# Sparse-head top-k threshold search rebuilt as a merge of two half-width searches, with the GpSimd tile split reordered

A Trainium2 kernel in raw Bass, reviewed for correctness before it was run.

## The reference

~~~python
import numpy as np
import jax
import jax.numpy as jnp
def _softmax(x, axis=-1):
    return jax.nn.softmax(x, axis=axis)
def _gelu(x):
    return jax.nn.gelu(x, approximate=True)
def _silu(x):
    return jax.nn.silu(x)
def _sigmoid(x):
    return jax.nn.sigmoid(x)
def _layernorm(x, axis=-1, eps=1e-05):
    m = jnp.mean(x, axis=axis, keepdims=True)
    v = jnp.var(x, axis=axis, keepdims=True)
    return (x - m) / jnp.sqrt(v + eps)
def _scatter_add(tgt, idx, src, axis=0):
    return tgt.at[idx].add(src)
def _segment_sum(src, seg, n):
    return jax.ops.segment_sum(src, seg, n)
kernel_name = 'mk_recurrent_d1_jaxref_r2_96d178'
def setup_inputs(seed: int=0):
    np.random.seed(seed)
    _w = jnp.asarray
    def _L0_attn_setup():
        import jax, jax.numpy as jnp
        import numpy as np
        D_MODEL = 512
        HEAD_DIM = 128
        MEMORY_SIZE = 64
        SPARSITY_RATIO = 0.1
        NEG_INF = -1000000000.0
        def _full_attention(x, qkv_w, scale):
            qkv = x @ qkv_w
            q, k, v = jnp.split(qkv, 3, axis=-1)
            scores = jnp.einsum('bsh,bth->bst', q, k) * scale
            probs = jax.nn.softmax(scores, axis=-1)
            return probs @ v
        def _sparse_global_attention(x, qkv_w, scale):
            qkv = x @ qkv_w
            q, k, v = jnp.split(qkv, 3, axis=-1)
            scores = jnp.einsum('bsh,bth->bst', q, k) * scale
            seq_len = x.shape[1]
            k_sparse = max(1, int(seq_len * SPARSITY_RATIO))
            topk_vals, _ = jax.lax.top_k(scores, k_sparse)
            kth = topk_vals[..., -1:]
            masked = jnp.where(scores >= kth, scores, NEG_INF)
            probs = jax.nn.softmax(masked, axis=-1)
            return probs @ v
        def _memory_head(x, memory_bank, memory_proj_w, mem_out_w, mem_out_b):
            x_proj = x @ memory_proj_w
            mem_scores = jnp.einsum('bsh,mh->bsm', x_proj, memory_bank)
            mem_weights = jax.nn.softmax(mem_scores, axis=-1)
            retrieved = jnp.einsum('bsm,mh->bsh', mem_weights, memory_bank)
            combined = jnp.concatenate([x_proj, retrieved], axis=-1)
            return combined @ mem_out_w + mem_out_b
        def _prediction_head(x, pred_in_w, pred_in_b, pred1_w, pred1_b, pred2_w, pred2_b):
            h = x @ pred_in_w + pred_in_b
            h = h @ pred1_w + pred1_b
            h = jax.nn.gelu(h, approximate=False)
            return h @ pred2_w + pred2_b
        key = jax.random.key(seed)
        ks = jax.random.split(key, 16)
        s = lambda fan_in: 1.0 / np.sqrt(fan_in)
        inp = {'x': jax.random.normal(ks[0], (2, 2048, D_MODEL), dtype=jnp.float32), 'local_qkv_w': jax.random.uniform(ks[1], (D_MODEL, 3 * HEAD_DIM), minval=-s(D_MODEL), maxval=s(D_MODEL)), 'sparse_qkv_w': jax.random.uniform(ks[2], (D_MODEL, 3 * HEAD_DIM), minval=-s(D_MODEL), maxval=s(D_MODEL)), 'memory_bank': jax.random.normal(ks[3], (MEMORY_SIZE, HEAD_DIM), dtype=jnp.float32), 'memory_proj_w': jax.random.uniform(ks[4], (D_MODEL, HEAD_DIM), minval=-s(D_MODEL), maxval=s(D_MODEL)), 'mem_out_w': jax.random.uniform(ks[5], (2 * HEAD_DIM, HEAD_DIM), minval=-s(2 * HEAD_DIM), maxval=s(2 * HEAD_DIM)), 'mem_out_b': jax.random.uniform(ks[6], (HEAD_DIM,), minval=-s(2 * HEAD_DIM), maxval=s(2 * HEAD_DIM)), 'pred_in_w': jax.random.uniform(ks[7], (D_MODEL, HEAD_DIM), minval=-s(D_MODEL), maxval=s(D_MODEL)), 'pred_in_b': jax.random.uniform(ks[8], (HEAD_DIM,), minval=-s(D_MODEL), maxval=s(D_MODEL)), 'pred1_w': jax.random.uniform(ks[9], (HEAD_DIM, 2 * HEAD_DIM), minval=-s(HEAD_DIM), maxval=s(HEAD_DIM)), 'pred1_b': jax.random.uniform(ks[10], (2 * HEAD_DIM,), minval=-s(HEAD_DIM), maxval=s(HEAD_DIM)), 'pred2_w': jax.random.uniform(ks[11], (2 * HEAD_DIM, HEAD_DIM), minval=-s(2 * HEAD_DIM), maxval=s(2 * HEAD_DIM)), 'pred2_b': jax.random.uniform(ks[12], (HEAD_DIM,), minval=-s(2 * HEAD_DIM), maxval=s(2 * HEAD_DIM)), 'warboss_w': jax.random.uniform(ks[13], (4 * HEAD_DIM, D_MODEL), minval=-s(4 * HEAD_DIM), maxval=s(4 * HEAD_DIM)), 'warboss_b': jax.random.uniform(ks[14], (D_MODEL,), minval=-s(4 * HEAD_DIM), maxval=s(4 * HEAD_DIM))}
        return inp
    _L0_attn_in = _L0_attn_setup()
    def _L0_ffn_setup():
        import jax, jax.numpy as jnp
        import numpy as np
        B, S, D = (4, 1024, 512)
        N_EXPERTS, EXPERT_SIZE = (16, 128)
        WIDTH = N_EXPERTS * EXPERT_SIZE
        key = jax.random.key(seed)
        k_x, k_w1, k_w2, k_g = jax.random.split(key, 4)
        x = jax.random.normal(k_x, (B, S, D), dtype=jnp.float32)
        w1 = jax.random.normal(k_w1, (D, WIDTH), dtype=jnp.float32) / np.sqrt(D).astype(np.float32)
        b1 = jnp.zeros((WIDTH,), dtype=jnp.float32)
        w2 = jax.random.normal(k_w2, (WIDTH, D), dtype=jnp.float32) / np.sqrt(WIDTH).astype(np.float32)
        b2 = jnp.zeros((D,), dtype=jnp.float32)
        return {'x': x, 'w1': w1, 'b1': b1, 'w2': w2, 'b2': b2}
    _L0_ffn_in = _L0_ffn_setup()
    _d = {'L0_attn_x': _L0_attn_in['x'], 'L0_attn_local_qkv_w': _L0_attn_in['local_qkv_w'], 'L0_attn_sparse_qkv_w': _L0_attn_in['sparse_qkv_w'], 'L0_attn_memory_bank': _L0_attn_in['memory_bank'], 'L0_attn_memory_proj_w': _L0_attn_in['memory_proj_w'], 'L0_attn_mem_out_w': _L0_attn_in['mem_out_w'], 'L0_attn_mem_out_b': _L0_attn_in['mem_out_b'], 'L0_attn_pred_in_w': _L0_attn_in['pred_in_w'], 'L0_attn_pred_in_b': _L0_attn_in['pred_in_b'], 'L0_attn_pred1_w': _L0_attn_in['pred1_w'], 'L0_attn_pred1_b': _L0_attn_in['pred1_b'], 'L0_attn_pred2_w': _L0_attn_in['pred2_w'], 'L0_attn_pred2_b': _L0_attn_in['pred2_b'], 'L0_attn_warboss_w': _L0_attn_in['warboss_w'], 'L0_attn_warboss_b': _L0_attn_in['warboss_b'], 'L0_ffn_w1': _L0_ffn_in['w1'], 'L0_ffn_b1': _L0_ffn_in['b1'], 'L0_ffn_w2': _L0_ffn_in['w2'], 'L0_ffn_b2': _L0_ffn_in['b2']}
    _x0 = _d['L0_attn_x']
    _d['L0_attn_x'] = jax.random.normal(jax.random.fold_in(jax.random.key(seed), 1), (8, 1024, 512), dtype=_x0.dtype)
    del _x0
    return _d
def reference(L0_attn_x, L0_attn_local_qkv_w, L0_attn_sparse_qkv_w, L0_attn_memory_bank, L0_attn_memory_proj_w, L0_attn_mem_out_w, L0_attn_mem_out_b, L0_attn_pred_in_w, L0_attn_pred_in_b, L0_attn_pred1_w, L0_attn_pred1_b, L0_attn_pred2_w, L0_attn_pred2_b, L0_attn_warboss_w, L0_attn_warboss_b, L0_ffn_w1, L0_ffn_b1, L0_ffn_w2, L0_ffn_b2):
    def _L0_attn_ref(x, local_qkv_w, sparse_qkv_w, memory_bank, memory_proj_w, mem_out_w, mem_out_b, pred_in_w, pred_in_b, pred1_w, pred1_b, pred2_w, pred2_b, warboss_w, warboss_b):
        import jax, jax.numpy as jnp
        import numpy as np
        D_MODEL = 512
        HEAD_DIM = 128
        MEMORY_SIZE = 64
        SPARSITY_RATIO = 0.1
        NEG_INF = -1000000000.0
        def _full_attention(x, qkv_w, scale):
            qkv = x @ qkv_w
            q, k, v = jnp.split(qkv, 3, axis=-1)
            scores = jnp.einsum('bsh,bth->bst', q, k) * scale
            probs = jax.nn.softmax(scores, axis=-1)
            return probs @ v
        def _sparse_global_attention(x, qkv_w, scale):
            qkv = x @ qkv_w
            q, k, v = jnp.split(qkv, 3, axis=-1)
            scores = jnp.einsum('bsh,bth->bst', q, k) * scale
            seq_len = x.shape[1]
            k_sparse = max(1, int(seq_len * SPARSITY_RATIO))
            topk_vals, _ = jax.lax.top_k(scores, k_sparse)
            kth = topk_vals[..., -1:]
            masked = jnp.where(scores >= kth, scores, NEG_INF)
            probs = jax.nn.softmax(masked, axis=-1)
            return probs @ v
        def _memory_head(x, memory_bank, memory_proj_w, mem_out_w, mem_out_b):
            x_proj = x @ memory_proj_w
            mem_scores = jnp.einsum('bsh,mh->bsm', x_proj, memory_bank)
            mem_weights = jax.nn.softmax(mem_scores, axis=-1)
            retrieved = jnp.einsum('bsm,mh->bsh', mem_weights, memory_bank)
            combined = jnp.concatenate([x_proj, retrieved], axis=-1)
            return combined @ mem_out_w + mem_out_b
        def _prediction_head(x, pred_in_w, pred_in_b, pred1_w, pred1_b, pred2_w, pred2_b):
            h = x @ pred_in_w + pred_in_b
            h = h @ pred1_w + pred1_b
            h = jax.nn.gelu(h, approximate=False)
            return h @ pred2_w + pred2_b
        scale = HEAD_DIM ** (-0.5)
        local_out = _full_attention(x, local_qkv_w, scale)
        sparse_out = _sparse_global_attention(x, sparse_qkv_w, scale)
        mem_out = _memory_head(x, memory_bank, memory_proj_w, mem_out_w, mem_out_b)
        pred_out = _prediction_head(x, pred_in_w, pred_in_b, pred1_w, pred1_b, pred2_w, pred2_b)
        combined = jnp.concatenate([local_out, sparse_out, mem_out, pred_out], axis=-1)
        return combined @ warboss_w + warboss_b
    def _L0_ffn_ref(x, w1, b1, w2, b2):
        import jax, jax.numpy as jnp
        import numpy as np
        B, S, D = (4, 1024, 512)
        N_EXPERTS, EXPERT_SIZE = (16, 128)
        WIDTH = N_EXPERTS * EXPERT_SIZE
        h = jax.nn.relu(jnp.einsum('bsd,dw->bsw', x, w1) + b1)
        return jnp.einsum('bsw,wd->bsd', h, w2) + b2
    x = L0_attn_x
    xn = _layernorm(x, axis=-1)
    s = _L0_attn_ref(xn, L0_attn_local_qkv_w, L0_attn_sparse_qkv_w, L0_attn_memory_bank, L0_attn_memory_proj_w, L0_attn_mem_out_w, L0_attn_mem_out_b, L0_attn_pred_in_w, L0_attn_pred_in_b, L0_attn_pred1_w, L0_attn_pred1_b, L0_attn_pred2_w, L0_attn_pred2_b, L0_attn_warboss_w, L0_attn_warboss_b)
    g = _silu(_L0_ffn_ref(xn, L0_ffn_w1, L0_ffn_b1, L0_ffn_w2, L0_ffn_b2))
    x = x + s * g
    return x
_drawn_inputs = setup_inputs
def setup_inputs(seed=0):
    import zlib
    import numpy as np
    out = dict(_drawn_inputs(seed))
    spreads = {'L0_ffn_b1': (0.0, 0.8), 'L0_ffn_b2': (0.0, 0.8)}
    factors = {'L0_attn_local_qkv_w': 8.0,
     'L0_attn_sparse_qkv_w': 6.516,
     'L0_attn_mem_out_b': 23.039,
     'L0_attn_pred_in_w': 4.701,
     'L0_attn_pred_in_b': 8.0,
     'L0_attn_pred1_w': 4.743,
     'L0_attn_pred1_b': 8.0,
     'L0_attn_pred2_w': 4.573,
     'L0_attn_pred2_b': 27.7,
     'L0_attn_warboss_b': 5.462,
     'L0_attn_memory_bank': 2.683}
    for name, (base, spread) in spreads.items():
        noise = np.random.default_rng([zlib.crc32(name.encode()), seed]).standard_normal(out[name].shape)
        drawn = base * np.exp(spread * noise) if base else spread * noise
        out[name] = jnp.asarray(drawn.astype(out[name].dtype))
    for name, factor in factors.items():
        out[name] = (out[name] * factor).astype(out[name].dtype)
    return out
~~~

## The kernel before

This version passed the check below.

Parts that the change does not touch are left out, as marked.

~~~python
from contextlib import ExitStack
import concourse.bass as bass
from concourse import mybir
F32 = mybir.dt.float32
F32R = mybir.dt.float32r
I32 = mybir.dt.int32
ALU = mybir.AluOpType
ACT = mybir.ActivationFunctionType
AX_X = mybir.AxisListType.X
P = 128
B, S, D = 8, 1024, 512
HD, MEM = 128, 64
WIDTH = 2048
KT = D // P
HALF = 512
TILES = S // P
HTILES = HALF // P
CH = WIDTH // P
TOPK = max(1, int(S * 0.1))
ROUNDS = (TOPK + 7) // 8
SCALE = HD ** -0.5
EPS = 1e-5
LOWEST = -3.0e38
RSQRT_SEED = float(0x5F3759DF)
NEWTON = 4
MP, PI, QL, QS, KL, KS, VL, VS = range(8)
JOBS = ["mp", "pi", "ql", "ms", "p1a", "p1b", "qs", "wt", "kl", "ret", "p2", "ks",
        "tr0", "tr1", "tr2", "tr3", "v01", "v23", "mo"]
NJ = len(JOBS)
BANKS = 8
U_KS, U_KL, U_VL, U_VS = 0, 2, 4, 6
T_QL, T_QS, T_MEM, T_PRED = range(4)
def wait_alone(eng, sem, value, passed):
    eng.wait_ge(sem, value)
    eng.sem_inc(passed, 1)
def product(nc, out, w_hi, w_lo, x_hi, x_lo, first, last):
    nc.tensor.matmul(out, w_hi, x_hi, start=first, stop=False)
    nc.tensor.matmul(out, w_hi, x_lo, start=False, stop=False)
    return nc.tensor.matmul(out, w_lo, x_hi, start=False, stop=last)
def build(nc, x, w, out):
    xnT_d = nc.dram_tensor("xnT_scratch", [2 * B, P, KT, HALF], F32)
    kv_d = nc.dram_tensor("kv_scratch", [B, P, 8, HALF], F32)
    tile_d = nc.dram_tensor("tile_scratch", [B * TILES, P, 4, P], F32)
    with ExitStack() as outer:
        def sb(name, shape, dt):
            return outer.enter_context(nc.sbuf_tensor(name, shape, dt))
        ident = sb("ident", [P, P], F32)
        ww_hi = sb("ww_hi", [P, KT, D], F32R)
        ww_lo = sb("ww_lo", [P, KT, D], F32R)
        rows_hi = sb("rows_hi", [P, D], F32R)
        rows_lo = sb("rows_lo", [P, D], F32R)
        pick = sb("pick", [P, 2, P], F32R)
        w2 = sb("w2", [P, CH, D], F32)
        b1 = sb("b1", [P, CH], F32)
        stage1(nc, x, w, xnT_d, kv_d, tile_d, ident, ww_hi, ww_lo, rows_hi, rows_lo, pick, w2, b1)
        stage2(nc, x, w, xnT_d, kv_d, tile_d, ident, ww_hi, ww_lo, rows_hi, rows_lo, pick, w2, b1, out)
def stage1(nc, x, w, xnT_d, kv_d, tile_d, ident, ww_hi, ww_lo, rows_hi, rows_lo, pick, w2, b1):
    XP, PIN, WT, RET = range(4)
    LO = ["xp", "pin", "gelu", "wt", "ret"]
    KV_SLOT = {"ks": 0, "kl": 1}
    LN_STEPS = 4 + 4 * NEWTON
    PER = 2 * NJ
    SM_LOADS = 9
    WQ_LOADS = 8
    with ExitStack() as ctx:
        def sb(name, shape, dt):
            return ctx.enter_context(nc.sbuf_tensor(name, shape, dt))
        def sem(name):
            return ctx.enter_context(nc.semaphore(name))
# ... lines 70 to 106 left out
        ps = ctx.enter_context(nc.psum_tensor("ps1", [P, BANKS, 512], F32))
# ... lines 108 to 132 left out
        sp_passed, pe_passed = sem("sp1_passed"), sem("pe_passed")
        def done(n, name):
            return KT + n * NJ + JOBS.index(name) + 1
        def bank(hh, name):
# ... lines 137 to 149 left out
        with nc.Block() as block:
            @block.sync
            def _(sp):
# ... lines 153 to 166 left out
                def steps(b):
                    for hh in range(2):
# ... lines 169 to 171 left out
                        sp.dma_start(xin[:, :, :],
                                     x[bass.ds(nb, 1), nh * HALF:(nh + 1) * HALF, :]
                                     .rearrange("a (t p) d -> p (a t) d", p=P)).then_inc(x_in, 16)
                        sp.wait_ge(bank_read, KT if first(n) else done(n - 1, "tr3"))
                        sp.dma_start(xnT_d[bass.ds(n, 1), :, :, :].rearrange("a p k n -> p (a k) n"),
                                     xnT[:, :, :]).then_inc(xnT_st, 16)
                        wait_alone(sp, bank_read, done(n, "v23"), sp_passed)
                        sp.dma_start(kv_d[bass.ds(b, 1), :, :, :]
                                     .rearrange("a p (u h) n -> p (a u) h n", h=2)[:, :, hh, :],
                                     kv_out[:, :, :]).then_inc(kv_st, 16)
                        sp.wait_ge(bank_read, done(n, "mo"))
                        sp.dma_start(tile_d[bass.ds(n * HTILES, HTILES), :, :, :].rearrange("t p s n -> p t (s n)"),
                                     tiles_out[:, :, :, :].rearrange("p t s n -> p t (s n)")).then_inc(tiles_st, 16)
# ... lines 185 to 207 left out
            def _(act):
# ... lines 209 to 231 left out
                def steps(b):
                    for hh in range(2):
                        n = 2 * b + hh
                        for name in JOBS:
                            src = ps[:, bank(hh, name), :]
                            act.wait_ge(job_done, done(n, name))
                            if name == "mp":
                                nc.scalar.activation(act32[:, XP, :], src, ACT.Copy)
# ... lines 240 to 292 left out
            def _(dve):
                def subtract(out, value, hi):
                    return nc.vector.tensor_tensor(out, value, hi.bitcast(F32), ALU.subtract)
                def layer_norm(n):
# ... lines 297 to 299 left out
                    step = [0]
                    def link(ins):
                        ins.then_inc(ln_step, 1)
                        step[0] = step[0] + 1
                        dve.wait_ge(ln_step, step[0])
                    for t in range(HTILES):
                        last = nc.vector.bn_stats(stats[:, t, :], xin[:, t, :])
# ... lines 307 to 323 left out
                for k in range(2 * KT):
                    dve.wait_ge(w_in[k], 16 * WQ_LOADS if k < KT else 16)
                    hi, lo_, src = ((wp_hi[:, k, :], wp_lo[:, k, :], wload[:, :]) if k < KT else
                                    (ww_hi[:, k - KT, :], ww_lo[:, k - KT, :], wload[:, 0:D]))
                    nc.vector.tensor_copy(hi, src).then_inc(prep, 1)
                    dve.wait_ge(prep, k + 1)
                    subtract(lo_, src, hi).then_inc(w_split, 1)
                    if k == KT - 1:
                        for kk in range(KT):
# ... lines 333 to 346 left out
                def steps(b):
                    for hh in range(2):
                        n = 2 * b + hh
                        for name, slot in (("mp", XP), ("pi", PIN)):
                            dve.wait_ge(bank_read, done(n, name))
                            subtract(act_lo[:, slot, :], act32[:, slot, :], act_hi[:, slot, :]).then_inc(lo_ready, 1)
                        dve.wait_ge(job_done, done(n, "ms"))
                        nc.vector.tensor_reduce(nmx[:, :], ps[:, bank(hh, "ms"), 0:HTILES * MEM]
                                                .rearrange("p (t m) -> p t m", m=MEM), AX_X, ALU.max,
                                                negate=True).then_inc(max_ready, 1)
                        dve.wait_ge(bank_read, done(n, "ms"))
                        nc.vector.reciprocal(einv[:, :], esum[:, :]).then_inc(inv_ready, 1)
                        dve.wait_ge(inv_ready, n + 1)
                        for t in range(HTILES):
                            last = nc.vector.tensor_scalar(we[:, t, :], we[:, t, :], einv[:, t:t + 1], None, ALU.mult)
                        last.then_inc(wn_ready, 1)
                        dve.wait_ge(bank_read, done(n, "p1b"))
                        nc.vector.tensor_copy(gelu_hi[:, :, :], gelu[:, :, :]).then_inc(ghi_ready, 1)
                        dve.wait_ge(ghi_ready, n + 1)
                        subtract(gelu_lo[:, :, :], gelu[:, :, :], gelu_hi[:, :, :]).then_inc(lo_ready, 1)
                        dve.wait_ge(bank_read, done(n, "wt"))
                        subtract(act_lo[0:MEM, WT, :], act32[0:MEM, WT % 2, :], act_hi[0:MEM, WT, :]).then_inc(lo_ready, 1)
                        layer_norm(n + 1)
                        dve.wait_ge(bank_read, done(n, "ret"))
                        subtract(act_lo[:, RET, :], act32[:, RET % 2, :], act_hi[:, RET, :]).then_inc(lo_ready, 1)
                        for k in range(KT):
                            dve.wait_ge(bank_read, done(n, f"tr{k}"))
                            subtract(xnT_lo[:, 1 - hh, k, :], xnT[:, k, :], xnT_hi[:, 1 - hh, k, :])\
                                .then_inc(xlo_ready, 1)
# ... lines 376 to 379 left out
            def _(pe):
# ... lines 381 to 394 left out
                def steps(b):
                    for hh in range(2):
                        n = 2 * b + hh
                        pe.wait_ge(xlo_ready, KT * (n + 1))
                        for name in JOBS:
# ... lines 400 to 405 left out
                            if name in columns:
                                c = slice(columns[name] * P, (columns[name] + 1) * P)
                                for k in range(KT):
                                    last = product(nc, dst, wp_hi[:, k, c], wp_lo[:, k, c], xnT_hi[:, hh, k, :],
                                                   xnT_lo[:, hh, k, :], k == 0, k == KT - 1)
                            elif name == "ms":
                                pe.wait_ge(lo_ready, lo(n, "xp"))
                                for t in range(HTILES):
                                    c = slice(t * P, (t + 1) * P)
                                    last = product(nc, dst[:, t * MEM:(t + 1) * MEM], act_hi[:, XP, c],
                                                   act_lo[:, XP, c], bkT_hi[:, :], bkT_lo[:, :], True, True)
# ... lines 417 to 440 left out
                            elif name in ("v01", "v23"):
                                v = slice(VL * P, (VS + 1) * P)
                                for tt in range(2):
                                    t = 2 * int(name == "v23") + tt
                                    c = slice(t * P, (t + 1) * P)
                                    for k in range(KT):
                                        last = product(nc, dst[:, tt * 2 * P:(tt + 1) * 2 * P], xnT_hi[:, hh, k, c],
                                                       xnT_lo[:, hh, k, c], wp_hi[:, k, v], wp_lo[:, k, v],
                                                       k == 0, k == KT - 1)
                            else:
                                if name == "tr0":
                                    pe.wait_ge(xn_ready, n + 2)
                                last = transposes(int(name[2]), bk)
                            last.then_inc(job_done, 1)
                steps(0)
                with pe.Fori(1, B) as b:
                    steps(b)
def stage2(nc, x, w, xnT_d, kv_d, tile_d, ident, ww_hi, ww_lo, rows_hi, rows_lo, pick, w2, b1, out):
    HC = CH // HTILES
    BC = 2 * CH
    GAP = 4
    with ExitStack() as ctx:
        def sb(name, shape, dt):
            return ctx.enter_context(nc.sbuf_tensor(name, shape, dt))
        def sem(name):
            return ctx.enter_context(nc.semaphore(name))
        xnT = sb("xnT", [P, 2, HALF], F32)
        xnT_hi = sb("xnT_hi", [P, KT, HALF], F32R)
        xnT_lo = sb("xnT_lo", [P, KT, HALF], F32R)
        kv = sb("kv", [P, 2, HALF], F32)
        kv_hi = sb("kv_hi", [P, 8, HALF], F32R)
        kv_lo = sb("kv_lo", [P, 8, HALF], F32R)
        tl = sb("tl", [P, 4, P], F32)
        tl_hi = sb("tl_hi", [P, 2, 4, P], F32R)
        tl_lo = sb("tl_lo", [P, 2, 4, P], F32R)
        w1 = sb("w1", [P, 2, KT, P], F32)
        w1_hi = sb("w1_hi", [P, 2, KT, P], F32R)
        w1_lo = sb("w1_lo", [P, 2, KT, P], F32R)
        w2_hi = sb("w2_hi", [P, 2, D], F32R)
        w2_lo = sb("w2_lo", [P, 2, D], F32R)
        h32 = sb("h32", [P, 2, HALF], F32)
        h_hi = sb("h_hi", [P, 2, HALF], F32R)
        h_lo = sb("h_lo", [P, 2, HALF], F32R)
        sc = sb("sc", [P, 2, S], F32)
        work = sb("work", [P, S], F32)
        m8 = sb("m8", [P, 8], F32)
        nms = sb("nms", [P, 2], F32)
        mxl = sb("mxl", [P, 1], F32)
        nml = sb("nml", [P, 1], F32)
        sums = sb("sums", [P, 2], F32)
        inv = sb("inv", [P, 2], F32)
        prob = sb("prob", [P, 2, S], F32)
        pT = sb("pT", [P, 2, 512], F32)
        pT_hi = sb("pT_hi", [P, S], F32R)
        pT_lo = sb("pT_lo", [P, S], F32R)
        at = sb("at", [P, 2, P], F32)
        at_hi = sb("at_hi", [P, 2, P], F32R)
        at_lo = sb("at_lo", [P, 2, P], F32R)
        mixed = sb("mixed", [P, HTILES, D], F32)
        gate = sb("gate", [P, HTILES, D], F32)
        xin = sb("xin", [P, 2, D], F32)
        scores = ctx.enter_context(nc.psum_tensor("scores", [P, S], F32))
        hid = ctx.enter_context(nc.psum_tensor("hid", [P, HALF], F32))
        o = ctx.enter_context(nc.psum_tensor("o", [P, D], F32))
        acc = ctx.enter_context(nc.psum_tensor("acc", [P, HTILES, D], F32))
        w1_in = [sem("w1_in0"), sem("w1_in1")]
        kv_in = [sem("kv_in0"), sem("kv_in1")]
        xn_in = [sem("xn_in0"), sem("xn_in1")]
        xr_in = [sem("xr_in0"), sem("xr_in1")]
        tl_in = sem("tl_in")
        out_st = [sem(f"out_st{t}") for t in range(HTILES)]
        w1_h, w1_l = sem("w1_h"), sem("w1_l")
        w2_h, w2_l = sem("w2_h"), sem("w2_l")
        kv_h, kv_l = sem("kv_h"), sem("kv_l")
        xn_h, xn_l = sem("xn_h"), sem("xn_l")
        tl_h, tl_l = sem("tl_h"), sem("tl_l")
        h_h, h_l = sem("h_h"), sem("h_l")
        pT_h, pT_l = sem("pT_h"), sem("pT_l")
        at_h, at_l = sem("at_h"), sem("at_l")
        f1_done = sem("f1_done")
        f2_done = sem("f2_done")
        ss_done = sem("ss_done")
        sl_done = sem("sl_done")
        tr_done = sem("tr_done")
        pv_done = sem("pv_done")
        mix_done = sem("mix_done")
        sc_ready = sem("sc_ready")
        tanh_ready = sem("tanh_ready")
        mix_ready = sem("mix_ready")
        es_ready = sem("es_ready")
        el_ready = sem("el_ready")
        pr_ready = sem("pr_ready")
        step = sem("step")
        nms_ready = sem("nms_ready")
        nml_step = sem("nml_step")
        nml_ready = sem("nml_ready")
        masked = sem("masked")
        invs_ready = sem("invs_ready")
        invl_ready = sem("invl_ready")
        gate_ready = sem("gate_ready")
        prod_ready = sem("prod_ready")
        fin_ready = sem("fin_ready")
        sp_passed, dve_passed = sem("sp_passed"), sem("dve_passed")
        STEPS = 2 * ROUNDS - 1
        def known_first(v, least):
            return isinstance(v, int) and v < least
        with nc.Block() as block:
            @block.sync
            def _(sp):
                def load_w1(C, c):
                    if not known_first(C, 2):
                        sp.wait_ge(w1_l, C - 1)
                    sp.dma_start(w1[:, c % 2, :, :], w["w1"].rearrange("(k p) n -> p k n", p=P)
                                 [:, :, (c % CH) * P:(c % CH + 1) * P]).then_inc(w1_in[c % 2], 16)
                def load_kv(g, u, b):
                    if not known_first(g, 2):
                        sp.wait_ge(kv_l, g - 1)
                    sp.dma_start(kv[:, u % 2, :], kv_d[bass.ds(b, 1), :, u, :]
                                 .rearrange("a p n -> p (a n)")).then_inc(kv_in[u % 2], 16)
                def load_xn(g, k, h):
                    if not known_first(g, 2):
                        sp.wait_ge(xn_l, g - 1)
                    sp.dma_start(xnT[:, k % 2, :], xnT_d[bass.ds(h, 1), :, k, :]
                                 .rearrange("a p n -> p (a n)")).then_inc(xn_in[k % 2], 16)
                def load_tl(m, src):
                    if not known_first(m, 1):
                        wait_alone(sp, tl_l, m, sp_passed)
                    sp.dma_start(tl[:, :, :], tile_d[bass.ds(src, 1), :, :, :]
                                 .rearrange("a p s n -> p (a s) n")).then_inc(tl_in, 16)
                load_tl(0, 0)
                load_kv(0, U_KS, 0)
                load_kv(1, U_KS + 1, 0)
                load_w1(0, 0)
                load_w1(1, 1)
                for k in range(KT):
                    load_xn(k, k, 0)
                load_w1(2, 2)
# ... lines 578 to 580 left out
                def load_x(m, b, T):
                    if not known_first(m, 2):
                        wait_alone(sp, fin_ready, m - 1, sp_passed)
                    sp.dma_start(xin[:, T % 2, :], x[bass.ds(b, 1), T * P:(T + 1) * P, :]
# ... lines 585 to 589 left out
                def slots(b):
                    nb = (b + 1) & (B - 1)
                    for T in range(TILES):
                        m, C, t = b * TILES + T, b * BC + T * HC, T % HTILES
                        pb, pT = (b, 0) if T >= HTILES else (b - 1, HTILES)
                        pm = m - t - HTILES
                        some = not known_first(m, HTILES)
                        load_w1(C + 4, T * HC + 4)
                        load_tl(m + 1, m + 1 if T < TILES - 1 else nb * TILES)
                        if t == 2:
                            load_x(m - 2, b, T - 2)
# ... lines 601 to 610 left out
                        if t == HTILES - 1:
                            hh = T // HTILES
                            g = KT * (2 * b + hh + 1)
                            nh = 2 * b + 1 if hh == 0 else 2 * nb
                            load_xn(g, 0, nh)
                            load_xn(g + 1, 1, nh)
                        if t == 0 and some:
                            load_x(pm + 2, pb, pT + 2)
                            store(pm, pb, pT)
                        load_w1(C + 5, T * HC + 5)
                        if t == 0 and some:
                            load_x(pm + 3, pb, pT + 3)
                            store(pm + 1, pb, pT + 1)
                        if t == 2 and some:
                            store(pm + 3, pb, pT + 3)
                        load_w1(C + 6, T * HC + 6)
# ... lines 627 to 649 left out
            def _(act):
                def hi(out_, src, ready):
                    return nc.scalar.activation(out_, src, ACT.Copy).then_inc(ready, 1)
                def split_w1(C, c):
                    act.wait_ge(w1_in[c % 2], 8 * (C - c % 2) + 16)
# ... lines 655 to 658 left out
                def split_xn(g, k):
                    act.wait_ge(xn_in[k % 2], 8 * (g - k % 2) + 16)
                    hi(xnT_hi[:, k, :], xnT[:, k % 2, :], xn_h)
                def split_tl(m, parity):
                    act.wait_ge(tl_in, 16 * m + 16)
                    hi(tl_hi[:, parity, :, :], tl[:, :, :], tl_h)
                def sparse_scores(m, parity):
                    act.wait_ge(ss_done, m + 1)
                    if not known_first(m, 2):
                        act.wait_ge(masked, m - 1)
                    nc.scalar.activation(sc[:, parity, :], scores[:, :], ACT.Copy, scale=SCALE).then_inc(sc_ready, 1)
                def chunk(C, c, h_next):
                    act.wait_ge(f1_done, C + 1)
# ... lines 672 to 690 left out
                def head_out(i, head):
                    act.wait_ge(pv_done, i + 1)
                    nc.scalar.activation(at[:, head, :], o[:, 0:P], ACT.Copy)
                    nc.scalar.activation(at_hi[:, head, :], o[:, 0:P], ACT.Copy).then_inc(at_h, 1)
                def gates(h):
                    act.wait_ge(f2_done, CH * (h + 1))
                    for t in range(HTILES):
# ... lines 698 to 714 left out
                def sparse_end(m):
                    act.wait_ge(invs_ready, m + 1)
                    nc.scalar.activation(prob[:, 1, :], prob[:, 1, :], ACT.Copy, scale=inv[:, 1:2]).then_inc(pr_ready, 1)
                    transposed(2 * m + 1)
                def slots(b):
# ... lines 720 to 770 left out
            def _(pool):
                def lo(out_, value, hi_, ready):
                    return nc.gpsimd.tensor_tensor(out_, value, hi_.bitcast(F32), ALU.subtract).then_inc(ready, 1)
                def split_w1(C, c):
                    pool.wait_ge(w1_h, C + 1)
# ... lines 776 to 779 left out
                def split_xn(g, k):
                    pool.wait_ge(xn_h, g + 1)
                    lo(xnT_lo[:, k, :], xnT[:, k % 2, :], xnT_hi[:, k, :], xn_l)
                def split_tl(m, parity):
                    pool.wait_ge(tl_h, m + 1)
                    lo(tl_lo[:, parity, :, :], tl[:, :, :], tl_hi[:, parity, :, :], tl_l)
                def chunk(C, c, h_next):
                    pool.wait_ge(h_h, C + 1)
# ... lines 788 to 801 left out
                def residual(m, T):
                    t = T % HTILES
                    pool.wait_ge(gate_ready, m + 1)
                    pool.wait_ge(mix_ready, m + 1)
                    nc.gpsimd.tensor_tensor(gate[:, t, :], gate[:, t, :], mixed[:, t, :], ALU.mult)\
                        .then_inc(prod_ready, 1)
                    pool.wait_ge(prod_ready, m + 1)
                    pool.wait_ge(xr_in[T % 2], 8 * (m - T % 2) + 16)
                    nc.gpsimd.tensor_tensor(gate[:, t, :], gate[:, t, :], xin[:, T % 2, :], ALU.add)\
                        .then_inc(fin_ready, 1)
                split_tl(0, 0)
                split_kv(0, U_KS)
                split_kv(1, U_KS + 1)
# ... lines 815 to 819 left out
                split_kv(3, U_KL + 1)
                def slots(b):
                    for T in range(TILES):
                        m, C, c = b * TILES + T, b * BC + T * HC, T * HC
                        h, t = 2 * b + T // HTILES, T % HTILES
                        some = not known_first(m, 1)
                        finish = t == 0 and not known_first(m, HTILES)
                        pm, pT = m - HTILES, (T - HTILES) % TILES
                        chunk(C, c, h + 1)
                        if some:
                            head_out(2 * m - 2, 0)
                        if T == 1:
                            split_kv(8 * b + GAP + 2, U_VS)
                            split_kv(8 * b + GAP + 3, U_VS + 1)
                        if T == TILES - 1:
                            split_kv(8 * b + GAP + 4, U_KS)
                            split_kv(8 * b + GAP + 5, U_KS + 1)
                        if finish:
                            residual(pm, pT)
                        if some:
                            transposed(2 * m - 1)
                        chunk(C + 1, c + 1, h + 1)
                        if T == 0:
                            split_kv(8 * b + GAP, U_VL)
                            split_kv(8 * b + GAP + 1, U_VL + 1)
                        if finish:
                            residual(pm + 1, pT + 1)
                        if some:
                            head_out(2 * m - 1, 1)
                        chunk(C + 2, c + 2, h + 1)
                        if T == TILES - 1:
                            split_kv(8 * b + GAP + 6, U_KL)
                            split_kv(8 * b + GAP + 7, U_KL + 1)
                        if finish:
                            residual(pm + 2, pT + 2)
                        if t == 1 and not known_first(m, HTILES):
                            residual(m - 2, (T - 2) % TILES)
                        split_tl(m + 1, (T + 1) % 2)
                        transposed(2 * m)
                        chunk(C + 3, c + 3, h + 1)
                slots(0)
                with pool.Fori(1, B) as b:
                    slots(b)
                head_out(2 * B * TILES - 2, 0)
                transposed(2 * B * TILES - 1)
                head_out(2 * B * TILES - 1, 1)
                for T in range(HTILES, TILES):
                    residual((B - 1) * TILES + T, T)
            @block.vector
            def _(dve):
                def apply_threshold(m, parity):
                    dve.wait_ge(es_ready, m + 1)
                    nc.vector.scalar_tensor_tensor(out=prob[:, 1, :], in0=sc[:, parity, :],
                                                   scalar=m8[:, (TOPK - 1) % 8:(TOPK - 1) % 8 + 1],
                                                   in1=prob[:, 1, :], op0=ALU.is_ge, op1=ALU.mult,
                                                   accum_out=sums[:, 1:2]).then_inc(masked, 1)
                    dve.wait_ge(masked, m + 1)
                    nc.vector.reciprocal(inv[:, 1:2], sums[:, 1:2]).then_inc(invs_ready, 1)
                def gates(h):
                    for t in range(HTILES):
                        dve.wait_ge(tanh_ready, HTILES * h + t + 1)
                        nc.vector.scalar_tensor_tensor(out=gate[:, t, :], in0=gate[:, t, :], scalar=1.0,
                                                       in1=acc[:, t, :], op0=ALU.add, op1=ALU.mult)\
                            .then_inc(gate_ready, 1)
                def full_max(m):
                    dve.wait_ge(sl_done, m + 1)
                    nc.vector.tensor_reduce(mxl[:, :], scores[:, :], AX_X, ALU.max).then_inc(nml_step, 1)
                    dve.wait_ge(nml_step, m + 1)
                    nc.vector.tensor_scalar(nml[:, :], mxl[:, :], -SCALE, None, ALU.mult).then_inc(nml_ready, 1)
                def full_inverse(m):
                    dve.wait_ge(el_ready, m + 1)
                    nc.vector.reciprocal(inv[:, 0:1], sums[:, 0:1]).then_inc(invl_ready, 1)
                def search(m, T, b):
                    done = 1 + STEPS * T
                    dve.wait_ge(step, done)
                    wait_alone(dve, sc_ready, m + 1, dve_passed)
                    for r in range(ROUNDS):
                        src = sc[:, T % 2, :] if r == 0 else work[:, :]
                        nc.vector.max(m8[:, :], src).then_inc(step, 1)
                        dve.wait_ge(step, done + 2 * r + 1)
                        if r == 0:
                            nc.vector.tensor_scalar(nms[:, T % 2:T % 2 + 1], m8[:, 0:1], -1.0, None, ALU.mult)\
                                .then_inc(nms_ready, 1)
                        if r < ROUNDS - 1:
                            nc.vector.match_replace(work[:, :], m8[:, :], src, LOWEST).then_inc(step, 1)
                            dve.wait_ge(step, done + 2 * r + 2)
                        if r == 1 and T % HTILES == 0 and not known_first(m, 1):
                            gates(2 * b + T // HTILES - 1)
                        if r == 6:
                            full_max(m)
                        if r == 7:
                            full_inverse(m)
                def slots(b):
                    for T in range(TILES):
                        m = b * TILES + T
                        if not known_first(m, 1):
                            apply_threshold(m - 1, (T - 1) % 2)
                        if T == 0:
                            if not known_first(m, 1):
                                nc.vector.sem_clear(step)
                            nc.vector.memset(m8[:, :], LOWEST).then_inc(step, 1)
                        search(m, T, b)
                slots(0)
                with dve.Fori(1, B) as b:
                    slots(b)
                apply_threshold(B * TILES - 1, 1)
                gates(2 * B - 1)
            @block.tensor
            def _(pe):
                def f1(C, c, h):
                    pe.wait_ge(w1_l, C + 1)
                    if not known_first(C, 1):
                        pe.wait_ge(h_h, C)
                    for k in range(KT):
                        if c % CH == 0:
                            pe.wait_ge(xn_l, KT * h + k + 1)
                        last = product(nc, hid[:, :], w1_hi[:, c % 2, k, :], w1_lo[:, c % 2, k, :],
                                       xnT_hi[:, k, :], xnT_lo[:, k, :], k == 0, k == KT - 1)
                    last.then_inc(f1_done, 1)
                def f2(C, c, h):
                    pe.wait_ge(h_l, C + 1)
                    pe.wait_ge(w2_l, C + 1)
                    start = c % CH == 0
                    if start and not known_first(C, 1):
                        pe.wait_ge(gate_ready, HTILES * h)
                    for t in range(HTILES):
                        last = product(nc, acc[:, t, :], h_hi[:, c % 2, t * P:(t + 1) * P],
                                       h_lo[:, c % 2, t * P:(t + 1) * P], w2_hi[:, c % 2, :], w2_lo[:, c % 2, :],
                                       start, False)
                        if c % CH == CH - 1:
                            nc.tensor.matmul(acc[:, t, :], pick[:, 1, :], rows_hi[:, :], start=False, stop=False)
                            last = nc.tensor.matmul(acc[:, t, :], pick[:, 1, :], rows_lo[:, :], start=False, stop=True)
                    last.then_inc(f2_done, 1)
                def head_scores(parity, slot, unit, done):
                    for j in range(2):
                        last = product(nc, scores[:, j * 512:(j + 1) * 512], tl_hi[:, parity, slot, :],
                                       tl_lo[:, parity, slot, :], kv_hi[:, unit + j, :], kv_lo[:, unit + j, :],
                                       True, True)
                    last.then_inc(done, 1)
                def transposes(i, head):
                    pe.wait_ge(pr_ready, i + 1)
                    for j in range(TILES):
                        last = nc.tensor.transpose(scores[:, j * P:(j + 1) * P], prob[:, head, j * P:(j + 1) * P],
                                                   ident[:, :])
                    last.then_inc(tr_done, 1)
                def head_out(i, unit):
                    pe.wait_ge(pT_l, 2 * i + 2)
                    for j in range(TILES):
                        u, c = unit + j // HTILES, slice((j % HTILES) * P, (j % HTILES + 1) * P)
                        last = product(nc, o[:, 0:P], kv_hi[:, u, c], kv_lo[:, u, c], pT_hi[:, j * P:(j + 1) * P],
                                       pT_lo[:, j * P:(j + 1) * P], j == 0, j == TILES - 1)
                    last.then_inc(pv_done, 1)
                def sparse_head_out(m, b_kv):
                    pe.wait_ge(at_h, 2 * m + 1)
                    pe.wait_ge(kv_l, b_kv)
                    head_out(2 * m + 1, U_VS)
                def mix(m, parity):
                    pe.wait_ge(at_l, 2 * m + 2)
                    for j in range(2):
                        product(nc, o[:, :], at_hi[:, j, :], at_lo[:, j, :], ww_hi[:, j, :], ww_lo[:, j, :],
                                j == 0, False)
                    for j in (T_MEM, T_PRED):
                        product(nc, o[:, :], tl_hi[:, parity, j, :], tl_lo[:, parity, j, :], ww_hi[:, j, :],
                                ww_lo[:, j, :], False, False)
                    nc.tensor.matmul(o[:, :], pick[:, 0, :], rows_hi[:, :], start=False, stop=False)
                    nc.tensor.matmul(o[:, :], pick[:, 0, :], rows_lo[:, :], start=False, stop=True)\
                        .then_inc(mix_done, 1)
                def sparse_scores(m, parity, kv_count):
                    pe.wait_ge(tl_l, m + 1)
                    if kv_count is not None:
                        pe.wait_ge(kv_l, kv_count)
                    head_scores(parity, T_QS, U_KS, ss_done)
                def slots(b):
                    for T in range(TILES):
                        m, C, c = b * TILES + T, b * BC + T * HC, T * HC
                        h, t = 2 * b + T // HTILES, T % HTILES
                        some = not known_first(m, 1)
                        if some:
                            pe.wait_ge(pT_h, 4 * m - 2)
                        sparse_scores(m, T % 2, 8 * b + 2 if T == 0 else None)
                        f1(C, c, h)
                        if some:
                            if not known_first(m, 2):
                                pe.wait_ge(mix_ready, m - 1)
                            head_out(2 * m - 2, U_VL)
# ... lines 1005 to 1036 left out
                mix(m, m % 2)
def program(nc, ins, out):
    names = {n.removeprefix("L0_attn_").removeprefix("L0_ffn_"): a for n, a in ins.items()}
    build(nc, names["x"], names, out)
_OUT = ((B, S, D), "float32")
_ORDER = ["L0_attn_x", "L0_attn_local_qkv_w", "L0_attn_sparse_qkv_w", "L0_attn_memory_bank",
# ... lines 1043 to 1045 left out
def kernel(**inputs):
# ... lines 1047 to 1052 left out
    for name in _ORDER:
        a = _np.ascontiguousarray(inputs[name])
        arrays[f"in_{name}"] = a
        args[name] = nc.dram_tensor(f"in_{name}", a.shape, _mybir.dt.from_np(a.dtype), kind="ExternalInput").ap()
    shape, dtype = _OUT
    out = nc.dram_tensor("out_0", shape, _mybir.dt.from_np(_np.dtype(dtype)), kind="ExternalOutput").ap()
# ... lines 1059 to 1062 left out
~~~

## The change

The sparse head needs the 102nd largest of 1024 scores per row. Instead of 13 rounds of max and match_replace over the full row, the new code takes the elementwise max and min of the two row halves. It then extracts the top 104 of the larger values and the top 56 of the smaller ones from 512-wide buffers, and gets the threshold as the max over min(L[k-j], S[j]). The two extraction chains are interleaved on the Vector engine, the gate and full-attention work is placed in later rounds, and GpSimd splits the next tile before two of the residuals that wait on the gates.

~~~diff
--- before.py
+++ after.py
@@ -17,11 +17,12 @@
 HTILES = HALF // P
 CH = WIDTH // P
 TOPK = max(1, int(S * 0.1))
 ROUNDS = (TOPK + 7) // 8
+ROUNDS_S = (TOPK // 2 + 7) // 8
 SCALE = HD ** -0.5
 EPS = 1e-5
-LOWEST = -3.0e38
+LOWEST, INFINITE = -3.0e38, float("inf")
 RSQRT_SEED = float(0x5F3759DF)
 NEWTON = 4
 MP, PI, QL, QS, KL, KS, VL, VS = range(8)
 JOBS = ["mp", "pi", "ql", "ms", "p1a", "p1b", "qs", "wt", "kl", "ret", "p2", "ks",
@@ -481,10 +482,14 @@
         h32 = sb("h32", [P, 2, HALF], F32)
         h_hi = sb("h_hi", [P, 2, HALF], F32R)
         h_lo = sb("h_lo", [P, 2, HALF], F32R)
         sc = sb("sc", [P, 2, S], F32)
-        work = sb("work", [P, S], F32)
-        m8 = sb("m8", [P, 8], F32)
+        larger = sb("larger", [P, S // 2], F32)
+        smaller = sb("smaller", [P, S // 2], F32)
+        top_l = sb("top_l", [P, 8 * ROUNDS], F32)
+        top_s = sb("top_s", [P, 1 + 8 * ROUNDS_S], F32)
+        ranked = sb("ranked", [P, 1 + 8 * ROUNDS_S], F32)
+        kth = sb("kth", [P, 1], F32)
         nms = sb("nms", [P, 2], F32)
         mxl = sb("mxl", [P, 1], F32)
         nml = sb("nml", [P, 1], F32)
         sums = sb("sums", [P, 2], F32)
@@ -540,9 +545,9 @@
         gate_ready = sem("gate_ready")
         prod_ready = sem("prod_ready")
         fin_ready = sem("fin_ready")
         sp_passed, dve_passed = sem("sp_passed"), sem("dve_passed")
-        STEPS = 2 * ROUNDS - 1
+        STEPS = 2 + (2 * ROUNDS - 1) + (2 * ROUNDS_S - 1) + 2
         def known_first(v, least):
             return isinstance(v, int) and v < least
         with nc.Block() as block:
             @block.sync
@@ -849,13 +854,13 @@
                         chunk(C + 2, c + 2, h + 1)
                         if T == TILES - 1:
                             split_kv(8 * b + GAP + 6, U_KL)
                             split_kv(8 * b + GAP + 7, U_KL + 1)
+                        split_tl(m + 1, (T + 1) % 2)
                         if finish:
                             residual(pm + 2, pT + 2)
                         if t == 1 and not known_first(m, HTILES):
                             residual(m - 2, (T - 2) % TILES)
-                        split_tl(m + 1, (T + 1) % 2)
                         transposed(2 * m)
                         chunk(C + 3, c + 3, h + 1)
                 slots(0)
                 with pool.Fori(1, B) as b:
@@ -866,12 +871,12 @@
                 for T in range(HTILES, TILES):
                     residual((B - 1) * TILES + T, T)
             @block.vector
             def _(dve):
-                def apply_threshold(m, parity):
+                def apply_threshold(m, T):
+                    dve.wait_ge(step, 1 + STEPS * (T + 1))
                     dve.wait_ge(es_ready, m + 1)
-                    nc.vector.scalar_tensor_tensor(out=prob[:, 1, :], in0=sc[:, parity, :],
-                                                   scalar=m8[:, (TOPK - 1) % 8:(TOPK - 1) % 8 + 1],
+                    nc.vector.scalar_tensor_tensor(out=prob[:, 1, :], in0=sc[:, T % 2, :], scalar=kth[:, :],
                                                    in1=prob[:, 1, :], op0=ALU.is_ge, op1=ALU.mult,
                                                    accum_out=sums[:, 1:2]).then_inc(masked, 1)
                     dve.wait_ge(masked, m + 1)
                     nc.vector.reciprocal(inv[:, 1:2], sums[:, 1:2]).then_inc(invs_ready, 1)
@@ -889,41 +894,66 @@
                 def full_inverse(m):
                     dve.wait_ge(el_ready, m + 1)
                     nc.vector.reciprocal(inv[:, 0:1], sums[:, 0:1]).then_inc(invl_ready, 1)
                 def search(m, T, b):
-                    done = 1 + STEPS * T
-                    dve.wait_ge(step, done)
+                    done = [1 + STEPS * T]
+                    def count(ins):
+                        ins.then_inc(step, 1)
+                        done[0] += 1
+                        return done[0]
                     wait_alone(dve, sc_ready, m + 1, dve_passed)
+                    lo_half, hi_half = sc[:, T % 2, 0:S // 2], sc[:, T % 2, S // 2:S]
+                    l_step = count(nc.vector.tensor_tensor(larger[:, :], lo_half, hi_half, ALU.max))
+                    s_step = count(nc.vector.tensor_tensor(smaller[:, :], lo_half, hi_half, ALU.min))
                     for r in range(ROUNDS):
-                        src = sc[:, T % 2, :] if r == 0 else work[:, :]
-                        nc.vector.max(m8[:, :], src).then_inc(step, 1)
-                        dve.wait_ge(step, done + 2 * r + 1)
+                        own = slice(8 * r, 8 * r + 8)
+                        dve.wait_ge(step, l_step)
+                        l_step = count(nc.vector.max(top_l[:, own], larger[:, :]))
+                        if r < ROUNDS_S:
+                            own_s = slice(1 + 8 * r, 9 + 8 * r)
+                            dve.wait_ge(step, s_step)
+                            s_step = count(nc.vector.max(top_s[:, own_s], smaller[:, :]))
+                        if r == ROUNDS_S:
+                            gates_of_half(m, T, b)
+                        if r == 9:
+                            full_max(m)
+                        if r == 11:
+                            full_inverse(m)
+                        if r < ROUNDS - 1:
+                            dve.wait_ge(step, l_step)
+                            l_step = count(nc.vector.match_replace(larger[:, :], top_l[:, own], larger[:, :], LOWEST))
+                        if r < ROUNDS_S - 1:
+                            dve.wait_ge(step, s_step)
+                            s_step = count(nc.vector.match_replace(smaller[:, :], top_s[:, own_s], smaller[:, :],
+                                                                   LOWEST))
                         if r == 0:
-                            nc.vector.tensor_scalar(nms[:, T % 2:T % 2 + 1], m8[:, 0:1], -1.0, None, ALU.mult)\
+                            nc.vector.tensor_scalar(nms[:, T % 2:T % 2 + 1], top_l[:, 0:1], -1.0, None, ALU.mult)\
                                 .then_inc(nms_ready, 1)
-                        if r < ROUNDS - 1:
-                            nc.vector.match_replace(work[:, :], m8[:, :], src, LOWEST).then_inc(step, 1)
-                            dve.wait_ge(step, done + 2 * r + 2)
-                        if r == 1 and T % HTILES == 0 and not known_first(m, 1):
-                            gates(2 * b + T // HTILES - 1)
-                        if r == 6:
-                            full_max(m)
-                        if r == 7:
-                            full_inverse(m)
+                    n = 1 + 8 * ROUNDS_S
+                    dve.wait_ge(step, l_step)
+                    merged = count(nc.vector.tensor_tensor(ranked[:, :], top_l[:, TOPK - n:TOPK], top_s[:, ::-1],
+                                                           ALU.min))
+                    dve.wait_ge(step, merged)
+                    count(nc.vector.tensor_reduce(kth[:, :], ranked[:, :], AX_X, ALU.max))
+                    assert done[0] == 1 + STEPS * (T + 1)
+                def gates_of_half(m, T, b):
+                    if T % HTILES == 0 and not known_first(m, 1):
+                        gates(2 * b + T // HTILES - 1)
                 def slots(b):
                     for T in range(TILES):
                         m = b * TILES + T
                         if not known_first(m, 1):
-                            apply_threshold(m - 1, (T - 1) % 2)
+                            apply_threshold(m - 1, (T - 1) % TILES)
                         if T == 0:
                             if not known_first(m, 1):
                                 nc.vector.sem_clear(step)
-                            nc.vector.memset(m8[:, :], LOWEST).then_inc(step, 1)
+                            nc.vector.memset(top_s[:, 0:1], INFINITE).then_inc(step, 1)
+                            dve.wait_ge(step, 1)
                         search(m, T, b)
                 slots(0)
                 with dve.Fori(1, B) as b:
                     slots(b)
-                apply_threshold(B * TILES - 1, 1)
+                apply_threshold(B * TILES - 1, TILES - 1)
                 gates(2 * B - 1)
             @block.tensor
             def _(pe):
                 def f1(C, c, h):
~~~

## The check

The check is the build for the chip, then a run in the instruction-level simulator with its race detector on. The run must end, and the outputs must be finite and agree with the reference within bounds. The ways it can end:

A. it passes
B. a data race: two accesses to the same memory (SBUF, PSUM or DRAM) that nothing orders, a PSUM bank conflict among them
C. a semaphore race: a wait that different increments can meet, or an increment or clear that is not ordered with a wait and can change what the wait sees
D. deadlock or hang: instructions wait on each other for ever, whether the build finds the cycle, the simulator stops, or the run times out
E. NaN or inf turns up in an output or on the way
F. wrong values: finite, but they differ from the reference by more than the check allows
G. a read of memory that was never written or still holds another tile's data, or an access out of bounds
H. the build refuses the kernel: no space, an operand or instruction that the hardware rules do not allow, or a check of the builder such as low-precision accumulation
I. the chip stops the program with an error

## The review, before the run

**Selection maths.** TOPK is 102, ROUNDS 13, ROUNDS_S 7. Each smaller value has a partner at least as large, so at most 51 of the top 102 lie in `smaller`, and 56 are extracted. `top_l[:, TOPK - n:TOPK]` with n = 57 is columns 45..101, so entry i is L of rank 46+i. `top_s[:, ::-1]` entry i is column 56-i, which is S of rank 56-i. The ranks sum to 102 everywhere, and the last entry pairs L102 with the infinity in column 0. Every candidate is at most the true threshold and the best j is covered. Max, min and the extraction copy fp32 values, so `is_ge` still compares against an exact score. Ties behave as in a multiset.

**`step` counts.** One search makes 2 + 13 + 12 + 7 + 6 + 2 = 42 increments, equal to `STEPS` and asserted. From the memset's 1, eight tiles reach 337. `apply_threshold` waits for `1 + STEPS * (T + 1)`, which is 337 at T = 7, before `nc.vector.sem_clear(step)`. No increment is outstanding at the clear, and only the Vector engine uses this semaphore.

**Interleaved waits.** In round 0 the counts are larger 2, smaller 3, max L 4, max S 5, match L 6, match S 7. Each reader waits for its own producer's count. A wait may now name an older count while a later one is in flight. The VectorE queue is strict FIFO (the Trainium skill, "TensorE: Matmul & The Clock Gate"). The old code already relied on a later increment covering earlier instructions, as in `last.then_inc(wn_ready, 1)`. The final wait on `l_step` is 41 and therefore also covers the last `top_s` write.

**Reused buffers.**
- `larger`, `smaller`, `top_l`, `top_s` and `ranked` are rewritten only after the full count was awaited in `apply_threshold`.
- `kth` is read by the masking op, whose `masked` increment is awaited before the next search.
- `nms` reads `top_l[:, 0:1]` after the count-4 wait.
- `sc[:, T % 2, :]` is released by `masked`, after all its readers.
- Columns 0..103 and 0..56 are all written before the merge.

**Deadlock.** The Vector engine's external waits keep their order: `es_ready`, `sc_ready`, `gates`, `full_max`, `full_inverse`. They only move to rounds 7, 9 and 11, with no new cross-engine wait between. `gates` still precedes `full_inverse`, which matters because PE waits on `gate_ready` at the start of a half.

**GpSimd reorder.** `split_tl(m + 1, ...)` needs `tl_h`, hence `load_tl(m + 1, ...)`. SP issues that near the start of the slot, before that slot's stores. The residuals that moved behind it cover only older mixes. At t = 2 and 3 no residual stood in front of the split, so the residual was not what protected `tl_lo`.

**Space.** Large stage 2 and outer tensors take 211,520 bytes per partition. The small ones take about 908, or 1,120 if rounded to 32 bytes. That fits under the about 208 KiB the Trainium skill's "SBUF — State Buffer" page gives as usable. The margin is only a few hundred bytes, so coarse padding would break it.

**Least trusted places.**
- `top_s[:, ::-1]` needs the builder, simulator and race detector to accept a negative step. The engine itself handles step -1 (the Trainium skill, "VectorE: DVE Perf Modes", lists step ±1 for its 16-bit mode).
- `memset(top_s[:, 0:1], INFINITE)` puts a real infinity in SBUF. It is consumed only by `ALU.min` against the finite L102, so nothing downstream is infinite. A check on intermediates, or an immediate that cannot encode infinity, would still stop the run. The rest of the code uses the finite `LOWEST`, so this path has no precedent here. It deserves the least trust.

Chances: A 0.62, B 0.05, C 0.04, D 0.04, E 0.09, F 0.03, G 0.02, H 0.10, I 0.01.
Forecast: A

## The result

The version produced NaN or inf.

~~~text
NonfiniteError: top_s has 128 nonfinite elements, 1.7543859649122806%
~~~

## The repair

A later version passed the same check. Against the failing version:

~~~diff
--- before.py
+++ after.py
@@ -15,19 +15,19 @@
 HALF = 512
 TILES = S // P
 HTILES = HALF // P
 CH = WIDTH // P
 TOPK = max(1, int(S * 0.1))
 ROUNDS = (TOPK + 7) // 8
 ROUNDS_S = (TOPK // 2 + 7) // 8
 SCALE = HD ** -0.5
 EPS = 1e-5
-LOWEST, INFINITE = -3.0e38, float("inf")
+LOWEST, HIGHEST = -3.0e38, 3.0e38
 RSQRT_SEED = float(0x5F3759DF)
 NEWTON = 4
 MP, PI, QL, QS, KL, KS, VL, VS = range(8)
 JOBS = ["mp", "pi", "ql", "ms", "p1a", "p1b", "qs", "wt", "kl", "ret", "p2", "ks",
         "tr0", "tr1", "tr2", "tr3", "v01", "v23", "mo"]
 NJ = len(JOBS)
 BANKS = 8
 U_KS, U_KL, U_VL, U_VS = 0, 2, 4, 6
 T_QL, T_QS, T_MEM, T_PRED = range(4)
@@ -940,19 +940,19 @@
                         gates(2 * b + T // HTILES - 1)
                 def slots(b):
                     for T in range(TILES):
                         m = b * TILES + T
                         if not known_first(m, 1):
                             apply_threshold(m - 1, (T - 1) % TILES)
                         if T == 0:
                             if not known_first(m, 1):
                                 nc.vector.sem_clear(step)
-                            nc.vector.memset(top_s[:, 0:1], INFINITE).then_inc(step, 1)
+                            nc.vector.memset(top_s[:, 0:1], HIGHEST).then_inc(step, 1)
                             dve.wait_ge(step, 1)
                         search(m, T, b)
                 slots(0)
                 with dve.Fori(1, B) as b:
                     slots(b)
                 apply_threshold(B * TILES - 1, TILES - 1)
                 gates(2 * B - 1)
             @block.tensor
             def _(pe):
~~~

## Why

**The fault.** The change defines `LOWEST, INFINITE = -3.0e38, float("inf")`. At `T == 0` of every batch it runs `nc.vector.memset(top_s[:, 0:1], INFINITE).then_inc(step, 1)`. That puts a true fp32 infinity into column 0 of all 128 partitions. It depends on no input, and the first time is in `slots(0)`, before the `Fori` loop.

**Why the cell exists.** Column 0 stands for "no value taken from `smaller`". With n = 57, the merge `nc.vector.tensor_tensor(ranked[:, :], top_l[:, TOPK - n:TOPK], top_s[:, ::-1], ALU.min)` pairs the last entry of `top_l[:, 45:102]`, the 102nd largest of `larger`, with column 0. The min must give that entry back unchanged, so the cell must be at least as large as any score.

**The message by arithmetic.** `ROUNDS_S` is (51 + 7) // 8 = 7, so `top_s` has 1 + 8 * 7 = 57 columns and 128 * 57 = 7296 elements. One column is 128 elements, and 128 / 7296 = 1.7543859649 %, the percentage in the message. The nonfinite elements therefore match exactly the one column that the memset writes.

The other 56 columns contribute none. The simulator fills unwritten memory with NaN, so a count over all of `top_s` straight after the first memset would have found 7296, unless stage 1, whose tensors are freed before stage 2 begins, had left finite data in those bytes. A count over the memset's own output would have given 100 %. The figures fit the merge's read of all 57 columns, after both extraction chains have filled the rest. They also fit a count that skips bytes never written. The message names no instruction and does not decide between these readings.

**What the fault is not.** It is not an overflow in the search, an unwritten column or a wrong threshold. By the code, min(L, inf) is L, so `ranked` and `kth` would hold only finite scores. The infinity is an intermediate value that the check does not allow.

**The repair.** Two lines matter, and they act together: `LOWEST, HIGHEST = -3.0e38, 3.0e38` and `nc.vector.memset(top_s[:, 0:1], HIGHEST)`. 3.0e38 lies below the largest fp32 value, about 3.4028e38, so the cell is finite. It stays an identity for min as long as every score is at most 3.0e38. The old `LOWEST` makes the mirror-image assumption for `match_replace`.

The repair removes the nonfinite value at its source. The threshold it yields is the same one the infinity would have yielded by the arithmetic above, so what it changes is the checked intermediate, not the selection.

Nothing else differs in the repair. The half-width searches, the reversed operand `top_s[:, ::-1]`, the `step` counts, the moved `gates`, `full_max` and `full_inverse`, and the moved `split_tl` all stand in the version that passed. None of them caused this failure.

**Not settled.** The evidence does not show which access raised the error. It also does not show whether the failing version's outputs would have agreed with the reference had the run gone on (not run).

## On a chip

By the code the infinity meets only `ALU.min` against a finite score, so the threshold should come out right and only the checker objects. This rests on the code alone: no page and no run shown tests an fp32 infinity in a VectorE memset or min.

## The review in hindsight

The review found the exact place, called it the one that "deserves the least trust", and wrote that "A check on intermediates" would stop the run. It then gave E 0.09 and chose A.

What went wrong is the weight given to "It is consumed only by `ALU.min` against the finite L102, so nothing downstream is infinite." That is true of `ranked` and `kth`. It answers whether the infinity spreads, though, not whether one may stand in a buffer. Ending E of the check says that NaN or inf may turn up "in an output or on the way", which covers this cell, so E needed far more than 0.09.

The code left no chance in the matter. `float("inf")` goes by an unconditional memset into `top_s`, on the first tile, for any input, and the merge reads that column. For this cell the open question was whether the run would stop at a nonfinite intermediate. The finite `LOWEST` on the same line, which the review itself noted, showed the convention that the kernel had passed with.

The selection maths, the `step` counts and the negative-step operand were judged right: the repaired version keeps them all and passes.

## What to carry to other kernels

When a change adds a sentinel, check whether the literal itself is finite, not only whether the infinity dies in the next min or max. This simulator check stopped on an infinity in an SBUF buffer that the code only ever compares away. In a min, a large finite value does the same work provided all data lie below it, as 3.0e38 did here. When a message gives a count and a percentage, divide them to recover the number of elements that were counted: 128 out of 7296 pointed straight at one column of 57.
